# A change to a kernel

A Trainium2 kernel in Tile. Each change is traced through the code before it is run; then its result is given, and at the end why.

## The kernel

This version passes the check below. Parts that the changes do not touch are left out, as marked.

~~~python
import math
from contextlib import ExitStack, contextmanager
import concourse.bass as bass
import concourse.tile as tile
from concourse import mybir
from concourse.masks import make_identity
from concourse._compat import with_exitstack
F32 = mybir.dt.float32
F16 = mybir.dt.float16
I32 = mybir.dt.int32
AF = mybir.ActivationFunctionType
ALU = mybir.AluOpType
N = 625
E = 20000
D = 512
P = 125
NC = N // P
NT = E // P
G = 4
NG = NT // G
GE = G * P
KD = D // 128
R = 8
NB = 4
MUL = 128
HM = MUL // 2
EPS = 1e-5
# ... lines 28 to 40 stand in the diff
        ea4 = const.tile([P, NT, 4], F32, name="ea4")
        x_all = const.tile([128, NC, D], F32, name="x")
        x = x_all[:P]
        nc.sync.dma_start(dst_i, a["dst"])
        nc.sync.dma_start(src_i, a["src"])
        nc.scalar.dma_start(ew, a["edge_weight"])
        T = 128 // R
        et_r = x_all.rearrange("p c d -> p (c d)")[:, :E // T].bitcast(I32)
        et = a["edge_type_row"]
        nc.sync.dma_start(et_r, bass.AP(
            tensor=et.tensor, offset=et.offset, ap=[[E // T, T], [0, R], [1, E // T]]))
        et_r = et_r.rearrange("p (k e) -> p k e", e=P)
        comp = const.tile([128, 2, NB], F32, name="comp")
        for l in range(2):
            cl = a[f"L1_gnn_comp{l}"]
            nc.scalar.dma_start(comp[:, l, :], bass.AP(
                tensor=cl.tensor, offset=cl.offset, ap=[[0, T], [NB, R], [1, NB]]))
        tile_i = temp.tile([P, NT], I32, name="tile_i")
        nc.gpsimd.iota(tile_i, pattern=[[1, NT]], base=0, channel_multiplier=0)
        iota_i = temp.tile([P, N], I32, name="iota_i")
        nc.gpsimd.iota(iota_i, pattern=[[1, N]], base=0, channel_multiplier=0)
        src_no = temp.tile([P, NC, 128], I32, name="src_no")
        nc.gpsimd.iota(src_no, pattern=[[P, NC], [1, 128]], base=0, channel_multiplier=0)
        row_no = const.tile([128, 1], I32, name="row_no")
        nc.gpsimd.iota(row_no, pattern=[[1, 1]], base=-64, channel_multiplier=1)
        ident = const.tile([128, 128], F32, name="ident")
        make_identity(nc, ident)
        ones = const.tile([P, 1], F32, name="ones")
        nc.vector.memset(ones, 1.0)
        eps = const.tile([P, 1], F32, name="eps")
        nc.vector.memset(eps, EPS)
        two = const.tile([128, 1], F32, name="two")
        nc.vector.memset(two, 2.0)
        tile_f = temp.tile([P, NT], F32, name="tile_f")
        nc.vector.tensor_copy(tile_f, tile_i)
        iota_f = const.tile([P, N], F32, name="iota_f")
        nc.vector.tensor_copy(iota_f, iota_i)
        iota_s = const.tile([P, NC, 128], F16, name="iota_s")
        row = const.tile([128, 1], F32, name="row")
        nc.vector.tensor_copy(row, row_no)
        blk_i = temp.tile([128, T, R], I32, name="blk_i")
        nc.gpsimd.iota(blk_i, pattern=[[-R, T], [-1, R]], base=0, channel_multiplier=1)
        rel_i = temp.tile([128, T, R], I32, name="rel_i")
        nc.gpsimd.iota(rel_i, pattern=[[0, T], [1, R]], base=0, channel_multiplier=0)
        blk = temp.tile([128, T, R], F32, name="blk")
        nc.vector.tensor_copy(blk, blk_i)
        nc.vector.tensor_scalar(blk, blk, 0.0, None, op0=ALU.is_equal)
        rel = temp.tile([128, T, R], F32, name="rel")
        nc.vector.tensor_copy(rel, rel_i)
        nc.vector.tensor_mul(rel, rel, blk)
        rel_no = const.tile([128, 1], F32, name="rel_no")
# ... lines 92 to 112 stand in the diff
        n_far = nc.values_load(far, min_val=0, max_val=E)
    with tc.If(n_far < 1) as ordered:
        gnn_body(tc, a, out, locals_of(locals()), True)
    with ordered.Else():
        gnn_body(tc, a, out, locals_of(locals()), False)
def tiles_chunks(t, near):
    if not near:
        return list(range(NC))
    lo = max(0, math.ceil(t * PACE - SLACK))
    hi = min(N - 1, math.floor((t + 1) * PACE + SLACK))
    return list(range(lo // P, hi // P + 1))
@with_exitstack
# ... lines 125 to 131 stand in the diff
    dram = ctx.enter_context(tc.tile_pool(name=f"dram{sfx}", bufs=1, space=bass.MemoryType.DRAM))
    where = [tiles_chunks(t, near) for t in range(NT)]
    first_t = [min(t for t in range(NT) if c in where[t]) for c in range(NC)]
    last_t = [max(t for t in range(NT) if c in where[t]) for c in range(NC)]
    pools = {}
    @contextmanager
    def banks(name, n_ps):
        with tc.tile_pool(name=f"ps_{name}{sfx}", bufs=n_ps, space=bass.MemoryType.PSUM) as p, \
                tc.tile_pool(name=f"acc_{name}{sfx}", bufs=1, space=bass.MemoryType.PSUM) as q:
            pools.update(ps=p, acc=q)
            yield
    def ps(name):
        return pools["ps"].tile([128, 512], F32, tag="ps", name=name)
    def accs(name):
        return [pools["acc"].tile([P, D], F32, tag=f"acc{c}", name=f"{name}{c}") for c in range(NC)]
    def chunks(v):
        return v.rearrange("(c p) d -> p c d", p=128)
    def bcast(v, n, parts=P):
        return bass.AP(tensor=v.tensor, offset=v.offset, ap=[[0, parts], [1, n]])
    hT = node.tile([128, KD, N], F32, tag="hT", name="hT")
    ef_ap = a["edge_attr_8"]
    def load_rest():
        nc.sync.dma_start(x, a["x"].rearrange("(c p) d -> p c d", p=P))
        nc.sync.dma_start(ea4, a["edge_attr_4"])
    def norm_stats(c, keep=lambda i: i):
        stats = work.tile([P, 6], F32, tag="stats1", name="stats1", bufs=NC)
        mv = work.tile([P, 2], F32, tag="mv1", name="mv1", bufs=NC)
        rstd = work.tile([P, 1], F32, tag="rstd1", name="rstd1", bufs=NC)
        keep(nc.vector.bn_stats(stats, x[:, c, :]))
        keep(nc.vector.bn_aggr(mv, stats))
        nc.scalar.activation(rstd, mv[:, 1:2], AF.Sqrt, bias=eps)
        return mv, rstd
    def norm_relu(h, c, stats, keep=lambda i: i):
        mv, rstd = stats
        off = work.tile([P, 1], F32, tag="off1", name="off1", bufs=NC)
        keep(nc.vector.reciprocal(rstd, rstd))
        keep(nc.vector.scalar_tensor_tensor(off, mv[:, 0:1], -1.0, rstd, op0=ALU.mult, op1=ALU.mult))
        nc.scalar.activation(h[:, c, :], x[:, c, :], AF.Relu, bias=off, scale=rstd)
# ... lines 170 to 174 left out
    def transposed(dst, v, c):
        t = ps("tr")
        for k in range(KD):
            nc.tensor.transpose(t[:, k * P:(k + 1) * P], v[:, k * 128:(k + 1) * 128], ident[:P, :P])
        nc.scalar.copy(dst[:, :, c * P:(c + 1) * P],
                       t[:, :KD * P].rearrange("p (k n) -> p k n", k=KD))
    def one_hot(t, weighted=False):
        o = work.tile([P, N], F32, tag="oh", name="oh", bufs=4)
# ... lines 183 to 185 left out
        if weighted:
            nc.vector.tensor_scalar(o, iota_f[:, cols], dst_f[:, t:t + 1], ew[:, t:t + 1],
                                    op0=ALU.is_equal, op1=ALU.mult)
        else:
            nc.vector.tensor_scalar(o, iota_f[:, cols], dst_f[:, t:t + 1], None, op0=ALU.is_equal)
        return o
    def gather(table, idx, t, dst, **kw):
        return nc.gpsimd.indirect_dma_start(
            out=dst, out_offset=None, in_=table,
            in_offset=bass.IndirectOffsetOnAxis(ap=idx[:, t:t + 1], axis=0), **kw)
# ... lines 196 to 199 left out
    def mish(pool, dst, z, parts, cols):
        def tmp(name):
            return pool.tile([128, 512], F32, tag=name, name=name)[:parts, :cols]
# ... lines 203 to 205 left out
        nc.vector.scalar_tensor_tensor(n, u, 2.0, u, op0=ALU.add, op1=ALU.mult)
        nc.scalar.activation(r, n, AF.Ln, bias=two[:parts])
        nc.scalar.activation(r, r, AF.Exp, scale=-1.0)
        nc.vector.scalar_tensor_tensor(e, n, 2.0, r, op0=ALU.add, op1=ALU.mult)
        nc.gpsimd.tensor_mul(q, n, r)
        nc.vector.scalar_tensor_tensor(q, e, 2.0, q, op0=ALU.subtract, op1=ALU.mult)
        nc.vector.scalar_tensor_tensor(dst, q, -1.0, z, op0=ALU.mult, op1=ALU.mult)
    def store_x():
        nc.sync.dma_start(out.rearrange("(c p) d -> p c d", p=P), x)
    def layer0(wts):
        with tc.tile_pool(name="layer0", bufs=2) as lp:
            wbig = wts.tile([128, 16, D], F32, tag="big", name="w0", bufs=2)
            nc.sync.dma_start(wbig[:, :8, :], chunks(a["L0_gnn_W"]))
            b0 = lp.tile([P, D], F32, name="b0", bufs=1)
            nc.sync.dma_start(b0, bcast(a["L0_gnn_b"], D))
# ... lines 221 to 223 left out
            REST = N - 512
            cnt = accs("cnt")
            rest0, rest1 = ps("rest0"), ps("rest1")
            for t in range(NT):
                os_ = lp.tile([P, N], F16, tag="ohs", name="ohs", bufs=4)
                od = lp.tile([P, N], F16, tag="ohd", name="ohd", bufs=4)
                nc.vector.tensor_scalar(os_, iota_h, src_f[:, t:t + 1], None, op0=ALU.is_equal)
                nc.vector.tensor_scalar(od, iota_h, dst_f[:, t:t + 1], None, op0=ALU.is_equal)
                first, last = t == 0, t == NT - 1
                for c in range(NC):
                    w = os_[:, c * P:(c + 1) * P]
                    nc.tensor.matmul(cnt[c], w, od[:, :512], start=first, stop=last)
# ... lines 236 to 240 left out
            cm = lp.tile([P, NC, N], F32, name="cm", bufs=1)
            for c in range(NC):
                nc.scalar.copy(cm[:, c, :512], cnt[c])
# ... lines 244 to 246 left out
            for c in range(NC):
                for s in range(NC):
                    nc.tensor.matmul(pc[:P, c:c + 1], cm[:, s, c * P:(c + 1) * P], ones,
# ... lines 250 to 253 left out
            mT = lp.tile([128, KD, N], F32, tag="mT", name="mT", bufs=1)
            for c in range(NC):
# ... lines 256 to 262 left out
                nc.vector.tensor_add(x[:, c, :], x[:, c, :], b0)
# ... lines 264 to 270 left out
    def layer1(wts):
        with tc.tile_pool(name="layer1", bufs=2) as lp:
            def relational(l, final):
# ... lines 274 to 277 left out
                comp = lp.tile([128, R * NB], F32, tag="comp", name="comp")
                nc.sync.dma_start(comp, bcast(a[f"L1_gnn_comp{l}"], R * NB, 128))
                bias = lp.tile([P, D], F32, tag="bias1", name="bias1")
                nc.sync.dma_start(bias, bcast(a[f"L1_gnn_bias{l}"], D))
                table = dram.tile([R * N, D], F32, tag=f"rel{l}", name=f"rel{l}")
                for r in range(R):
                    wr = lp.tile([128, KD * D], F32, tag="wr", name="wr")
                    for b in range(NB):
                        bb = basis[:, b * KD:(b + 1) * KD, :].rearrange("p k d -> p (k d)")
                        co = comp[:, r * NB + b:r * NB + b + 1]
                        if b == 0:
                            nc.vector.tensor_scalar_mul(wr, bb, co)
                        else:
                            nc.vector.scalar_tensor_tensor(wr, bb, co, wr, op0=ALU.mult, op1=ALU.add)
                    st = lp.tile([P, NC, D], F32, tag="st", name="st")
                    for c in range(NC):
                        p = ps("rel")
                        for k in range(KD):
                            nc.tensor.matmul(p[:P, :], hT[:, k, c * P:(c + 1) * P], wr[:, k * D:(k + 1) * D],
                                             start=k == 0, stop=k == KD - 1)
                        nc.scalar.copy(st[:, c, :], p[:P, :])
                    nc.sync.dma_start(table[r * N:(r + 1) * N, :].rearrange("(c p) d -> p c d", p=P), st)
                acc = accs(f"agg{l}")
                for c in range(NC):
                    for k in range(KD):
                        nc.tensor.matmul(acc[c], hT[:, k, c * P:(c + 1) * P], loop[:, k, :],
                                         start=k == 0, stop=False)
                for t in range(NT):
                    m = lp.tile([P, D], F32, tag="gath", name="gath", bufs=8)
                    gather(table, row_i, t, m)
                    scatter(acc, t, one_hot(t, weighted=True), m, seeded=True)
                for c in range(NC):
                    if final:
                        nc.vector.tensor_add(x[:, c, :], x[:, c, :], bias)
                        nc.vector.tensor_add(x[:, c, :], acc[c], x[:, c, :])
                    else:
                        nc.vector.tensor_add(h[:, c, :], acc[c], bias)
                        nc.vector.tensor_scalar_max(h[:, c, :], h[:, c, :], 0.0)
                        transposed(hT, h[:, c, :], c)
            h = pre_norm()
            for c in range(NC):
                transposed(hT, h[:, c, :], c)
            relational(0, False)
# ... lines 321 to 334 stand in the diff
                    K = NT // T
# ... lines 336 to 342 stand in the diff
                    ew_k = ew.rearrange("p (t k) -> p k t", k=K)
                    keep = tc.keep_in_program_order
# ... lines 345 to 356 stand in the diff
                            q0 = i * NQ + (i > 0)
                            v = by_k[:, ks, :, q0:q0 + NQ]
# ... lines 359 to 404 stand in the diff
                        if s == NS // 2:
                            h = node.tile([P, NC, D], F32, tag="h", name="h")
                            stats = [norm_stats(c, keep) for c in range(NC)]
                        if s == NS // 2 + 1:
                            for c in range(NC):
                                norm_relu(h, c, stats[c], keep)
                with tc.tile_pool(name="layer0n", bufs=2) as lp, banks("z", 8):
                    w0 = [lp.tile([128, KD, D], F32, name=f"w0{i}", bufs=1) for i in range(2)]
                    for i in range(2):
                        nc.sync.dma_start(w0[i], chunks(a["L0_gnn_W"][i * D:(i + 1) * D, :]))
                    b0 = lp.tile([P, D], F32, name="b0", bufs=1)
                    nc.sync.dma_start(b0, bcast(a["L0_gnn_b"], D))
                    for c in range(NC):
                        transposed(hT, h[:, c, :], c)
                        nc.vector.tensor_add(x[:, c, :], x[:, c, :], b0)
                    pc = ps("pc")
                    for c in range(NC):
                        for s in range(NC):
                            nc.tensor.matmul(pc[:P, c:c + 1], cnt[:, s, c * P:(c + 1) * P], ones,
                                             start=s == 0, stop=s == NC - 1)
                    rc = lp.tile([P, NC], F32, tag="rc", name="rc")
                    nc.vector.tensor_scalar_max(rc, pc[:P, :NC], 1.0)
                    nc.vector.reciprocal(rc, rc)
                    sT = lp.tile([128, KD, N], F32, name="sT", bufs=1)
                    for f in range(KD):
                        for n0, n1 in ((0, 512), (512, N)):
                            p = ps("nsum")
                            for s in range(NC):
                                nc.tensor.matmul(p[:, :n1 - n0], h[:, s, f * 128:(f + 1) * 128],
                                                 cnt[:, s, n0:n1], start=s == 0, stop=s == NC - 1)
                            nc.scalar.copy(sT[:, f, n0:n1], p[:, :n1 - n0])
                    for c in range(NC):
                        for i, v in enumerate((hT, sT)):
                            p = ps("l0")
                            for k in range(KD):
                                nc.tensor.matmul(p[:P, :], v[:, k, c * P:(c + 1) * P], w0[i][:, k, :],
# ... lines 441 to 443 left out
                            else:
                                nc.vector.scalar_tensor_tensor(x[:, c, :], p[:P, :], rc[:, c:c + 1], x[:, c, :],
                                                               op0=ALU.mult, op1=ALU.add)
            with tc.tile_pool(name="layer1n", bufs=1) as lp, banks("y", 3):
# ... lines 448 to 450 left out
                for l in range(2):
# ... lines 452 to 467 left out
                    for s in range(NC + 1):
                        if s < NC:
                            hbs[s] = lp.tile([P, NB, D], F32, tag="hb", name="hb", bufs=2)
                            for b in range(NB):
# ... lines 472 to 477 left out
                                else:
                                    nc.scalar.copy(hbs[s][:, b, :], p[:P, :])
                        if s > 0:
                            hb = hbs.pop(s - 1)
                            if l == 1 and s == NC:
                                h = node.tile([P, NC, D], F32, tag="h", name="h")
                                tab = dram.tile([N, D], F32, tag="up", name="up")
                            for c in range(NC):
                                for b in range(NB):
                                    nc.tensor.matmul(acc[c], adj[:, s - 1, l * NB + b, c * P:(c + 1) * P],
# ... lines 488 to 499 left out
    def layer2():
        with tc.tile_pool(name="layer2", bufs=2) as lp:
# ... lines 502 to 522 left out
            s4 = SILU_2MOM / math.sqrt(64.0)
            nc.vector.tensor_scalar_mul(w4[:, :, :3, :], w4[:, :, :3, :], s4)
            nc.vector.tensor_scalar_mul(w4[:, :, 3, :], w4[:, :, 3, :], s4 / math.sqrt(3.0))
            h = pre_norm()
            tabs = [dram.tile([N, 4 * HM], F32, tag=f"up{hf}", name=f"up{hf}") for hf in range(2)]
            for c in range(NC):
                t = ps("tr2")
                hv = h[:, c, MUL:].rearrange("p (u m) -> p m u", m=3)
                nc.tensor.transpose(t[:, :P], h[:, c, :MUL], ident[:P, :P])
                for m in range(3):
                    nc.tensor.transpose(t[:, (1 + m) * P:(2 + m) * P], hv[:, m, :], ident[:P, :P])
                nc.scalar.copy(hT[:, :, c * P:(c + 1) * P],
# ... lines 535 to 540 left out
                nc.scalar.activation(st, p[:P, :].rearrange("p (k h u) -> p h k u", k=4, h=2), AF.Copy,
                                     scale=1.0 / math.sqrt(MUL))
# ... lines 543 to 546 left out
            def radial(g):
                ef = lp.tile([8, GE], F32, tag="ef", name="ef", bufs=3)
                nc.sync.dma_start(ef, a["edge_attr_8"][:, g * GE:(g + 1) * GE])
                v, scale = ef, 1.0 / math.sqrt(8.0)
# ... lines 551 to 560 left out
            mT = node.tile([128, KD, N], F32, tag="h", name="mT2")
            for hf in range(2):
                acc = accs(f"msg{hf}")
                for g in range(NG):
                    t0 = g * G
                    gt = lp.tile([P, G, 4, HM], F32, tag="gup", name="gup", bufs=3)
                    for j in range(G):
                        gather(tabs[hf], src_i, t0 + j, gt[:, j].rearrange("p k u -> p (k u)"))
# ... lines 569 to 573 left out
                    for i in range(G // 2):
# ... lines 575 to 581 left out
                        nc.scalar.copy(w[:, 2 * i:2 * i + 2].rearrange("p j k u -> p (j k u)"), p[:P, :])
                    y = ea4[:, t0:t0 + G, :]
                    y0 = y[:, :, 0:1, None].to_broadcast([P, G, 2, HM])
                    y1 = y[:, :, 1:4, None].to_broadcast([P, G, 3, HM])
# ... lines 586 to 591 left out
                    nc.vector.tensor_mul(msg[:, :, 1:4, 1, :],
                                         wy[:, :, 1:2, :].to_broadcast([P, G, 3, HM]), gt[:, :, 1:4, :])
                    nc.vector.tensor_mul(q, w[:, :, 1, :], gt[:, :, 0, :])
                    nc.vector.tensor_mul(msg[:, :, 1:4, 0, :],
                                         q[:, :, None, :].to_broadcast([P, G, 3, HM]), y1)
# ... lines 597 to 600 left out
                    for j in range(G):
                        t = t0 + j
# ... lines 603 to 608 left out
            so = 1.0 / (math.sqrt(2.0 * MUL) * 10.0)
            for c in range(NC):
# ... lines 611 to 615 left out
                nc.vector.scalar_tensor_tensor(x[:, c, :MUL], p[:P, :MUL], so, x[:, c, :MUL],
                                               op0=ALU.mult, op1=ALU.add)
                xv = x[:, c, MUL:].rearrange("p (v m) -> p m v", m=3)
                nc.vector.scalar_tensor_tensor(xv, p[:P, MUL:].rearrange("p (m v) -> p m v", m=3), so, xv,
                                               op0=ALU.mult, op1=ALU.add)
    def layer2_weights(pool):
# ... lines 622 to 640 left out
        s4 = SILU_2MOM / math.sqrt(64.0)
        nc.vector.tensor_scalar_mul(w4[:, :3, :], w4[:, :3, :], s4)
        nc.vector.tensor_scalar_mul(w4[:, 3, :], w4[:, 3, :], s4 / math.sqrt(3.0))
        return w_up, w1, w2, w3, w4, w_out, s4, e0
    def ef_of(s, i):
        e = s * 2 * GE + i * P
        return bass.AP(tensor=ef_ap.tensor, offset=ef_ap.offset + e, ap=[[E, 8], [2 * P, G], [1, P]])
    def table_rows(h, c, w_up, tab, bank):
# ... lines 649 to 651 left out
        nc.tensor.transpose(t[:, :P], h[:, c, :MUL], ident[:P, :P])
        for m in range(3):
            nc.tensor.transpose(t[:, (1 + m) * P:(2 + m) * P], hv[:, m, :], ident[:P, :P])
        nc.scalar.copy(hT[:, :, cs], t[:, :4 * P].rearrange("p (k n) -> p k n", k=4))
# ... lines 656 to 659 left out
        nc.scalar.activation(h[:, c, :], p[:P, :], AF.Copy, scale=1.0 / math.sqrt(MUL))
        nc.scalar.dma_start(tab[cs, :], h[:, c, :])
    def layer2_near(w2s, w1ab, wm3a, uh, h, tab, loads):
        W = 32
        NS = NT // (2 * G)
        with tc.tile_pool(name="layer2n", bufs=2) as lp, \
                tc.tile_pool(name="ps2n", bufs=1, space=bass.MemoryType.PSUM) as pp:
            def ps2(name):
                return pp.tile([128, 512], F32, tag="ps", name=name, bufs=2)
            def bank(name):
                return pp.tile([128, 512], F32, tag="tpw", name=name, bufs=4)
            w_up, w1, w2, w3, w4, w_out, s4, e0 = w2s
            hid = {}
            def radial(q, i):
# ... lines 674 to 685 left out
                p = [ps2("mlp") for _ in range(2)]
# ... lines 687 to 693 left out
                for r in range(2):
                    nc.scalar.activation(hid[q][r], p[r][:, :GE], AF.Silu, scale=s4 if i else 1.0 / math.sqrt(8.0))
            for c in range(NC - 2, NC):
                table_rows(h, c, w_up, tab, bank)
            mT = lp.tile([128, 8, N], F32, name="mT2", bufs=1)
            nc.gpsimd.memset(mT, 0.0)
            got, sums, ohs, msgs = {}, {}, {}, {}
            def base_of(g):
                return min(max(math.ceil(g * G * PACE - SLACK), 0), N - W)
            def rows(s):
                got[s] = []
                for j in range(2 * G):
                    got[s].append(lp.tile([P, D], F32, tag="gup", name="gup", bufs=12))
                    gather(tab, src_i, s * 2 * G + j, got[s][-1])
            def hots(s, step):
                ts = slice(s * 2 * G, (s + 1) * 2 * G)
                if step < 2:
                    if step == 0:
                        ohs[s] = (lp.tile([P, 2 * G, 4, W], F32, tag="ohy", name="ohy"),
                                  lp.tile([P, 2 * G, W], F32, tag="eq", name="eq"))
                    g = 2 * s + step
                    b = base_of(g)
                    nc.vector.tensor_tensor(ohs[s][1][:, step * G:(step + 1) * G, :],
                                            iota_f[:, None, b:b + W].to_broadcast([P, G, W]),
                                            dst_f[:, g * G:(g + 1) * G, None].to_broadcast([P, G, W]),
                                            op=ALU.is_equal)
                else:
                    oh, eq = ohs[s]
                    q = slice(2 * step - 4, 2 * step - 2)
                    nc.vector.tensor_mul(oh[:, :, q, :], eq[:, :, None, :].to_broadcast([P, 2 * G, 2, W]),
                                         ea4[:, ts, q, None].to_broadcast([P, 2 * G, 2, W]))
            def product(s, i):
                for r in range(2):
                    rws = slice(r * 64, (r + 1) * 64)
                    p = pp.tile([128, 512], F32, tag="tpw", name="tpw", bufs=4)
# ... lines 729 to 731 left out
                    g = got[s][2 * i + r].rearrange("p (k u) -> p k u", u=MUL)
                    m = lp.tile([P, 2, 4, MUL], F32, tag="msg", name="msg", bufs=7)
                    nc.vector.tensor_mul(m[:, :, 0, :], pv[:, 0:2, :],
                                         g[:, 0:1, :].to_broadcast([P, 2, MUL]))
                    nc.vector.tensor_mul(m[:, :, 1:, :], pv[:, 2:4, None, :].to_broadcast([P, 2, 3, MUL]),
                                         g[:, None, 1:, :].to_broadcast([P, 2, 3, MUL]))
                    msgs[s, 2 * i + r] = m
            def scatter2(s, i):
                g = 2 * s + i // 2
                if i % 2 == 0:
                    sums[g] = pp.tile([128, 3 * MUL], F32, tag="sum", name="sum", bufs=2)
                A = sums[g]
                for j in (2 * i, 2 * i + 1):
                    m, oh = msgs.pop((s, j)), ohs[s][0]
                    done = set()
                    def add(r, c, q, v):
                        nc.tensor.matmul(A[r * W:(r + 1) * W, c * MUL:c * MUL + v.shape[1]], oh[:, j, q, :], v,
                                         start=j % G == 0 and r not in done, stop=j % G == G - 1,
                                         skip_group_check=True, tile_position=(0, r * W))
                        done.add(r)
                    add(0, 0, 0, m[:, 0, 0:3, :].rearrange("p k u -> p (k u)"))
                    add(1, 0, 0, m[:, 0, 3, :])
                    add(2, 0, 2, m[:, 1, 0, :])
                    add(3, 0, 1, m[:, 1, 1, :])
                    add(1, 1, 1, m[:, 1, 0, :])
                    add(2, 1, 3, m[:, 1, 0, :])
                    add(3, 0, 2, m[:, 1, 2, :])
                    add(3, 0, 3, m[:, 1, 3, :])
            def evict(g):
                v = lp.tile([128, 3 * MUL], F32, tag="sv", name="sv")
                for n, c in ((128, 0), (96, 1), (32, 2)):
                    nc.scalar.copy(v[:n, c * MUL:(c + 1) * MUL], sums[g][:n, c * MUL:(c + 1) * MUL])
                sums[g] = v
            def collect(g):
# ... lines 766 to 768 left out
                for n, c in ((128, 0), (96, 1), (32, 2)):
                    nc.tensor.transpose(t[:, o:o + n], v[:n, c * MUL:(c + 1) * MUL], ident[:n, :n])
                    o += n
                b = base_of(g)
                nc.vector.tensor_add(mT[:, :, b:b + W], t[:, :o].rearrange("p (k n) -> p k n", n=W),
                                     mT[:, :, b:b + W])
            last_of = [max(g for g in range(NG) if base_of(g) < (c + 1) * P) for c in range(NC)]
            so = 1.0 / (math.sqrt(2.0 * MUL) * 10.0)
            order = ((0, 3), (5, 4), (2, 7), (6, 1))
            h3 = node.tile([P, NC, D], F32, tag="h", name="h3")
            tabs = [dram.tile([N, D], F32, tag=v, name=v) for v in ("xs", "xd")]
# ... lines 780 to 787 left out
            def nodes(c, step):
                cs = slice(c * P, (c + 1) * P)
                if step == 0:
# ... lines 791 to 795 left out
                    nc.vector.scalar_tensor_tensor(x[:, c, :MUL], p[:P, :MUL], so, x[:, c, :MUL],
                                                   op0=ALU.mult, op1=ALU.add)
                    xv = x[:, c, MUL:].rearrange("p (v m) -> p m v", m=3)
                    nc.vector.scalar_tensor_tensor(xv, p[:P, MUL:].rearrange("p (m v) -> p m v", m=3), so, xv,
                                                   op0=ALU.mult, op1=ALU.add)
# ... lines 801 to 803 left out
                elif step == 2:
                    p = bank("tr3")
                    for k in range(KD):
                        nc.tensor.transpose(p[:, k * P:(k + 1) * P], h3[:, c, k * 128:(k + 1) * 128],
                                            ident[:P, :P])
                    nc.scalar.copy(hT[:, :, cs], p[:, :KD * P].rearrange("p (k n) -> p k n", k=KD))
                else:
# ... lines 811 to 815 left out
                    nc.scalar.copy(st3[:, i, :], p[:P, :])
                    nc.scalar.dma_start(tabs[i][cs, :], st3[:, i, :])
            pairs = [(s, j) for s in range(NS) for j in range(G)]
# ... lines 819 to 822 left out
            for q in range(4):
                hots(0, q)
            LAG = 2
            for i in range(len(pairs) + LAG + 2):
                if i < len(pairs):
# ... lines 828 to 830 left out
                    if 2 <= 2 * q < NS - 2 and step in (1, 3, 5):
                        radial(q + 1, step // 2)
                    if s + 1 < NS:
                        if j == 0:
                            rows(s + 1)
                        hots(s + 1, j)
# ... lines 837 to 858 left out
    def normalized(dst, v):
# ... lines 860 to 865 left out
        nc.scalar.activation(rstd, mv[:, :, 1], AF.Sqrt, bias=eps)
        (nc.vector.reciprocal(rstd, rstd))
        for c in range(NC):
            (nc.vector.tensor_scalar(dst[:, c, :], v[:, c, :], mv[:, c, 0:1], rstd[:, c:c + 1],
                                         op0=ALU.subtract, op1=ALU.mult))
    def layer3(wts):
        with tc.tile_pool(name="layer3", bufs=2) as lp:
# ... lines 873 to 882 left out
            xs = dram.tile([N, D], F32, tag="xs", name="xs")
            xd = dram.tile([N, D], F32, tag="xd", name="xd")
            for i, tab in enumerate((xs, xd)):
                st = lp.tile([P, NC, D], F32, tag="st", name="st3", bufs=1)
                for c in range(NC):
# ... lines 888 to 891 left out
                    if i == 0:
                        nc.scalar.copy(st[:, c, :], p[:P, :])
# ... lines 894 to 901 left out
            def rows(g):
# ... lines 903 to 906 left out
                for j in range(G):
# ... lines 908 to 910 left out
                    gather(xs, src_i, t, a_s)
                    gather(xd, dst_i, t, a_d)
# ... lines 913 to 915 left out
            def first(g, f):
# ... lines 917 to 919 left out
                for j in range(G):
                    nc.tensor.matmul(p[:, j * P:(j + 1) * P], gs[j][:, f * 128:(f + 1) * 128],
                                     ident[:P, :P], start=False, stop=j == G - 1)
# ... lines 923 to 950 left out
            sent(NT - 1, m)
            mT = lp.tile([128, KD, N], F32, tag="zT", name="aT")
# ... lines 953 to 956 left out
            uT = lp.tile([128, KD, N], F32, tag="zT", name="uT")
# ... lines 958 to 979 left out
    def layer3_near(wts, wm2, own, h_tabs, uh):
        keep = tc.keep_in_program_order
        with tc.tile_pool(name="layer3n", bufs=2) as lp, banks("c", 6):
# ... lines 983 to 986 left out
            W = 32
            def base_of(g):
                return min(max(math.ceil(g * G * PACE - SLACK), 0), N - W)
            mT = node.tile([128, KD, N], F32, tag="hT", name="aT")
# ... lines 991 to 1007 left out
            dn = [dn[64:, g, :GE].bitcast(I32) for g in range(NW)]
            def rows(g):
# ... lines 1010 to 1012 left out
                if g < NW:
                    base = min(max(math.floor(g * G * PACE) - 24, 0), N - 64)
                    keep(nc.sync.dma_start(wx[g][:64, :], a["L3_gnn_W1"][2 * D:, :]))
                    keep(nc.sync.dma_start(wx[g][64:, :], xd[base:base + 64, :]))
                    keep(nc.sync.dma_start(dn[g], bcast(a["dst_row"][0, ge], GE, 64)))
                    keep(nc.vector.tensor_scalar(rt[64:, :], dn[g], float(base), row[64:, :],
                                                 op0=ALU.subtract, op1=ALU.is_equal))
# ... lines 1020 to 1022 left out
                for j in range(G):
                    gs.append(lp.tile([P, D], F32, tag="gath", name="g_s", bufs=12))
                    keep(gather(xs, src_i, g * G + j, gs[-1]))
                edges[g] = rt, gs
            def rows_added(g):
                for j in range(G):
                    keep(gather(xd, dst_i, g * G + j, edges[g][1][j], compute_op=ALU.add))
            def bounded(v, parts, cols, tag, bufs):
                u = lp.tile([128, width.get(tag, cols)], F32, tag=tag, name=tag, bufs=bufs)[:parts, :cols]
# ... lines 1032 to 1041 left out
            def times_quotient(v, e):
                n = lp.tile([128, G * D], F32, tag="um", name="n", bufs=1)[:v.shape[0], :v.shape[1]]
                keep(nc.vector.scalar_tensor_tensor(n, e, 2.0, e, op0=ALU.add, op1=ALU.mult))
# ... lines 1045 to 1050 left out
            def first(g):
                rt, gs = edges.pop(g)
                z = lp.tile([128, KD, GE], F32, tag="z", name="z", bufs=3)
                parts = ((0, 1), (2, 3)) if g == 0 else (range(G),)
                zv = flat(z).rearrange("p (a f e) -> p a f e", a=len(parts), f=KD)
                zs[g] = zv
                for n, js in enumerate(parts):
                    cols = slice(js[0] * P, (js[-1] + 1) * P)
                    ne = len(js) * P
                    pf = [ps("z1") for _ in range(KD)]
                    for f in range(KD):
                        half = slice(f % 2 * 64, f % 2 * 64 + 64) if g >= NW else slice(0, 128)
                        w = w1c if g >= NW else wx[g]
                        nc.tensor.matmul(pf[f][:, :ne], w[half, f * 128:(f + 1) * 128], rt[half, cols],
                                         start=True, stop=False)
                    for f in range(KD):
                        fs = slice(f * 128, (f + 1) * 128)
                        for i, j in enumerate(js):
                            nc.tensor.matmul(pf[f][:, i * P:(i + 1) * P], gs[j][:, fs], ident[:P, :P],
                                             start=False, stop=j == js[-1], is_transpose=True)
                        keep(nc.vector.tensor_scalar(zv[:, n, f, :], pf[f][:, :ne], b1[:, f:f + 1], None,
                                                     op0=ALU.add))
# ... lines 1073 to 1086 left out
            def sent(g):
# ... lines 1088 to 1092 left out
                base = base_of(g)
                acc[g] = pools["acc"].tile([128, 128], F32, tag="acc", name="agg3", bufs=2)
                o = work.tile([P, G, W], F32, tag="oh", name="oh")
                nc.vector.tensor_tensor(o, iota_f[:, None, base:base + W].to_broadcast([P, G, W]),
                                        dst_f[:, g * G:(g + 1) * G, None].to_broadcast([P, G, W]),
                                        op=ALU.is_equal)
                for j in range(G):
                    for i in range(KD):
                        nc.tensor.matmul(acc[g][i * W:(i + 1) * W, :], o[:, j, :],
                                         m[:, j, i * 128:(i + 1) * 128], start=j == 0, stop=j == G - 1,
                                         skip_group_check=True, tile_position=(0, i * W))
# ... lines 1104 to 1106 left out
            def collected(g):
                base = base_of(g)
                t = ps("trs")
                nc.tensor.transpose(t[:, :128], acc.pop(g), ident)
                keep(nc.vector.tensor_add(mT[:, :, base:base + W],
                                          t[:, :128].rearrange("p (f n) -> p f n", n=W),
                                          mT[:, :, base:base + W]))
# ... lines 1114 to 1125 left out
            def update_turn(c):
                u = nodes.pop(c)
                t = ps("tr")
                for k in range(KD):
                    nc.tensor.transpose(t[:, k * P:(k + 1) * P], u[:, k * 128:(k + 1) * 128], ident[:P, :P])
# ... lines 1131 to 1150 left out
            def update_root(c):
                y, mv, rstd = nodes[c]
                keep(nc.scalar.activation(rstd, mv[:, 1:2], AF.Sqrt, bias=eps))
            def update_end(c):
# ... lines 1155 to 1157 left out
                for i in range(n):
# ... lines 1159 to 1161 left out
                    keep(nc.vector.scalar_tensor_tensor(x[:, c, cols], y[:, cols], rstd, x[:, c, cols],
                                                        op0=ALU.mult, op1=ALU.add))
# ... lines 1164 to 1236 left out
    if near:
        wts2 = ctx.enter_context(tc.tile_pool(name="wts2", bufs=1))
        w2s, h2, tab2 = layers01_near(wts2)
    else:
        load_rest()
        row_i = node.tile([P, NT], I32, name="row_i")
        iota_h = node.tile([P, N], F16, name="iota_h")
        nc.vector.tensor_copy(iota_h, iota_f)
        et_i = node.tile([P, NT], I32, name="et_i")
        nc.sync.dma_start(et_i, a["edge_type_8"])
        et_f = node.tile([P, NT], F32, name="et_f")
        nc.vector.tensor_copy(et_f, et_i)
        nc.vector.scalar_tensor_tensor(row_i, et_f, float(N), src_f, op0=ALU.mult, op1=ALU.add)
        with banks("a", 3), tc.tile_pool(name="wts01", bufs=2) as wts:
            layer0(wts)
            layer1(wts)
    with tc.tile_pool(name="wts3", bufs=1) as wts:
# ... lines 1254 to 1283 left out
def kernel(**inputs):
# ... lines 1285 to 1287 left out
    def rows_first(v):
        return np.ascontiguousarray(np.swapaxes(v.reshape((NT, P) + v.shape[1:]), 0, 1))
    nc = bacc.Bacc("TRN2", target_bir_lowering=False, num_devices=1)
    arrays, args = {}, {}
    for name, v in inputs.items():
        v = np.asarray(v)
        if name in ("src", "dst", "edge_type_8", "edge_weight", "edge_attr_4"):
            v = rows_first(v)
        elif name in ("edge_attr_8", "edge_attr_64", "L0_gnn_W"):
            v = v.T
        if name == "dst":
# ... lines 1299 to 1309 left out
    out = nc.dram_tensor("out_x", (N, D), F32, kind="ExternalOutput").ap()
# ... lines 1311 to 1314 left out
~~~

## The check

Each version is built for the chip and then run in the instruction-level simulator with its race detector on. The run must end, and the outputs must be finite and agree with the reference within bounds. A version can fail by a data race, a semaphore race, a deadlock, NaN or inf, wrong values, a read of memory that it has not written, or a refusal by the build. The simulator fills memory that was never written with NaN and refuses most reads of bytes that still belong to an earlier tile. Tile gives a tile its slot at its first write; tiles of one tag take their slots in the order in which the code first writes them, while other ready work may be reordered; a deadlock over slots is found when the kernel is built.

## Change 1, to the kernel above

~~~diff
--- before.py
+++ after.py
@@ -28,13 +28,19 @@
 SILU_2MOM = 1.679177
 PACE = P * N / E
 SLACK = 8
+NS = NT // (2 * G)
+STEP = 4
+WT = 12
+WS = (2 * G - 1) * STEP + WT
 def locals_of(v):
-    return [v[k] for k in "src_i dst_i src_f dst_f ew ea4 x iota_f ident ones eps two row iota_s rel_no mine et_r comp".split()]
+    return [v[k] for k in ("src_i dst_i src_f dst_f ew ea4 x iota_f ident ones eps two row iota_s rel_no mine et_r comp rel "
+                           "base_i").split()]
 @with_exitstack
 def tile_gnn(ctx: ExitStack, tc: tile.TileContext, a: dict, out: bass.AP):
     nc = tc.nc
     const = ctx.enter_context(tc.tile_pool(name="const", bufs=1))
-    with tc.tile_pool(name="temp", bufs=1) as temp:
+    with tc.tile_pool(name="temp", bufs=1) as temp, \
+            tc.tile_pool(name="flag", bufs=1, space=bass.MemoryType.PSUM) as flag:
         src_i = const.tile([P, NT], I32, name="src_i")
         dst_i = const.tile([P, NT], I32, name="dst_i")
         ew = const.tile([P, NT], F32, name="ew")
@@ -92,21 +98,45 @@
         nc.vector.reduce_sum(rel_no, rel.rearrange("p t r -> p (t r)"), axis=mybir.AxisListType.X)
         mine = const.tile([128, T], F32, name="mine")
         nc.vector.reduce_sum(mine, blk, axis=mybir.AxisListType.X)
+        top = temp.tile([P, 128], F32, name="top")
+        nc.vector.memset(top, 0.0)
+        nc.vector.memset(top[0:1, :], 1.0)
+        step_i = temp.tile([P, NS, 2 * G], I32, name="step_i")
+        nc.gpsimd.iota(step_i, pattern=[[0, NS], [STEP, 2 * G]], base=0, channel_multiplier=0)
+        step_f = temp.tile([P, NS, 2 * G], F32, name="step_f")
+        nc.vector.tensor_copy(step_f, step_i)
+        nc.vector.tensor_scalar(step_f[:, 0, :], step_f[:, 0, :], -float(STEP), 0.0, op0=ALU.add, op1=ALU.max)
+        nc.vector.tensor_scalar(step_f[:, NS - 1, :], step_f[:, NS - 1, :], float(STEP), float(WS - WT),
+                                op0=ALU.add, op1=ALU.min)
         dst_f = const.tile([P, NT], F32, name="dst_f")
         nc.vector.tensor_copy(dst_f, dst_i)
+        by_s = dst_f.rearrange("p (s j) -> p s j", j=2 * G)
+        rel = x_all.rearrange("p c d -> p (c d)")[:P, -NT:].rearrange("p (s j) -> p s j", j=2 * G)
+        base_i = const.tile([1, NS], I32, name="base_i")
+        base_f = temp.tile([128, NS], F32, name="base_f")
+        pb = flag.tile([128, 512], F32, name="pb")
+        nc.tensor.matmul(pb[:, :NS], top, by_s[:, :, G], start=True, stop=True)
+        nc.vector.tensor_sub(rel, by_s, step_f)
         off = temp.tile([P, NT], F32, name="off")
         nc.vector.scalar_tensor_tensor(off, tile_f, -PACE, dst_f, op0=ALU.mult, op1=ALU.add)
         out_lo = temp.tile([P, NT], F32, name="out_lo")
         nc.vector.tensor_scalar(out_lo, off, -float(SLACK), None, op0=ALU.is_lt)
         nc.vector.tensor_scalar(off, off, PACE + SLACK, None, op0=ALU.is_gt)
         nc.vector.tensor_add(off, off, out_lo)
+        nc.vector.tensor_scalar(base_f, pb[:, :NS], -float(STEP * G + (WT - STEP) // 2), 0.0,
+                                op0=ALU.add, op1=ALU.max)
+        nc.vector.tensor_scalar_min(base_f, base_f, float(N - WS))
+        nc.vector.tensor_copy(base_i, base_f[:1, :])
+        nc.vector.tensor_sub(rel, rel, base_f[:P, :, None].to_broadcast([P, NS, 2 * G]))
+        flat_rel = rel.rearrange("p s j -> p (s j)")
+        nc.vector.scalar_tensor_tensor(off, flat_rel, 0.0, off, op0=ALU.is_lt, op1=ALU.add)
+        nc.vector.scalar_tensor_tensor(off, flat_rel, WT - 1.0, off, op0=ALU.is_gt, op1=ALU.add)
         n_out = const.tile([P, 1], F32, name="n_out")
         nc.vector.reduce_sum(n_out, off, axis=mybir.AxisListType.X)
         far = const.tile([1, 1], I32, name="far")
-        with tc.tile_pool(name="flag", bufs=1, space=bass.MemoryType.PSUM) as fp:
-            pf = fp.tile([128, 512], F32, name="pf")
-            nc.tensor.matmul(pf[:1, :1], n_out, ones, start=True, stop=True)
-            nc.vector.tensor_copy(far, pf[:1, :1])
+        pf = flag.tile([128, 512], F32, name="pf")
+        nc.tensor.matmul(pf[:1, :1], n_out, ones, start=True, stop=True)
+        nc.vector.tensor_copy(far, pf[:1, :1])
         src_f = const.tile([P, NT], F32, name="src_f")
         nc.vector.tensor_copy(src_f, src_i)
         nc.vector.tensor_copy(iota_s, src_no)
@@ -125,7 +155,7 @@
 def gnn_body(ctx: ExitStack, tc: tile.TileContext, a: dict, out: bass.AP, consts, near: bool):
     nc = tc.nc
     (src_i, dst_i, src_f, dst_f, ew, ea4, x, iota_f, ident, ones, eps, two, row, iota_s, rel_no,
-     mine, et_r, comp) = consts
+     mine, et_r, comp, rel, base_i) = consts
     sfx = "n" if near else "g"
     node = ctx.enter_context(tc.tile_pool(name=f"node{sfx}", bufs=1))
     work = ctx.enter_context(tc.tile_pool(name=f"work{sfx}", bufs=2))
@@ -321,14 +351,13 @@
             relational(1, True)
     def layers01_near(wts2):
         NQ = 2 * NB
-        W = 20
-        NS = NT // (2 * G)
         BF16 = mybir.dt.bfloat16
-        low = [min(max(math.ceil(t * PACE - SLACK), 0), N - W) for t in range(NT)]
         with tc.tile_pool(name="adjacency", bufs=1) as bp:
             adj = bp.tile([P, NC, NQ, N], F32, name="adj")
+            nc.gpsimd.memset(adj, 0.0)
             with tc.tile_pool(name="counts", bufs=1) as cp:
                 cnt = cp.tile([P, NC, N], F32, name="cnt")
+                nc.gpsimd.memset(cnt, 0.0)
                 with tc.tile_pool(name="build", bufs=2) as lp, \
                         tc.tile_pool(name="ps_build", bufs=8, space=bass.MemoryType.PSUM) as pp:
                     T = 128 // R
@@ -336,7 +365,6 @@
                     cd = lp.tile([128, T, NQ], F32, name="cd", bufs=1)
                     nc.vector.tensor_mul(cd, mine[:, :, None].to_broadcast([128, T, NQ]),
                                          comp.rearrange("p l b -> p (l b)")[:, None, :].to_broadcast([128, T, NQ]))
-                    oh_r = lp.tile([128, K, P], F32, name="oh_r", bufs=1)
                     parts = lp.tile([P, NT, 3 * NQ + 1], BF16, name="parts", bufs=1)
                     nc.gpsimd.memset(parts[:, :, NQ:NQ + 1], 1.0)
                     by_k = parts.rearrange("p (t k) q -> p k t q", k=K)
@@ -345,12 +373,13 @@
                     def coefficients(k0):
                         ks = slice(k0, min(k0 + 4, K))
                         n = ks.stop - k0
-                        keep(nc.vector.tensor_scalar(oh_r[:, ks, :], et_r[:, ks, :], rel_no, None,
+                        oh_r = lp.tile([128, 4, P], F32, tag="oh_r", name="oh_r")
+                        keep(nc.vector.tensor_scalar(oh_r[:, :n, :], et_r[:, ks, :], rel_no, None,
                                                      op0=ALU.is_equal))
                         p = pp.tile([128, 4, T, NQ], F32, tag="q", name="pco")
                         for k in range(n):
-                            nc.tensor.matmul(p[:P, k], oh_r[:, k0 + k, :], cd, start=True, stop=True)
-                        co = lp.tile([P, 4, T, NQ], F32, tag="co", name="co")[:, :n]
+                            nc.tensor.matmul(p[:P, k], oh_r[:, k, :], cd, start=True, stop=True)
+                        co = lp.tile([P, 4, T, NQ], F32, tag="co", name="co", bufs=1)[:, :n]
                         keep(nc.vector.tensor_mul(co, p[:P, :n],
                                                   ew_k[:, ks, :, None].to_broadcast([P, n, T, NQ])))
                         for i in range(3):
@@ -359,46 +388,46 @@
                             keep(nc.vector.tensor_copy(v, co))
                             if i < 2:
                                 keep(nc.vector.tensor_sub(co, co, v))
+                    flat_rel = rel.rearrange("p s j -> p (s j)")
+                    eq = lp.tile([P, NT, WT], BF16, name="eq", bufs=1)
+                    def hots(t0, t1):
+                        keep(nc.vector.tensor_tensor(
+                            eq[:, t0:t1, :], iota_f[:, None, :WT].to_broadcast([P, t1 - t0, WT]),
+                            flat_rel[:, t0:t1, None].to_broadcast([P, t1 - t0, WT]), op=ALU.is_equal))
+                    hots(0, G)
                     coefficients(0)
-                    end = 0
                     for s in range(NS):
-                        b0 = low[s * 2 * G]
-                        wd = low[(s + 1) * 2 * G - 1] + W - b0
-                        q = [pp.tile([128, NQ + 1, 48], F32, tag="q", name="q") for _ in range(NC)]
+                        q = [pp.tile([128, NQ + 1, WS], F32, tag="q", name="q") for _ in range(NC)]
                         for i in range(2):
-                            eq = lp.tile([P, G, W], BF16, tag="eq", name="eq")
-                            rh = lp.tile([P, G, 3 * NQ + 1, W], BF16, tag="rh", name="rh", bufs=3)
+                            rh = lp.tile([P, G, 3 * NQ + 1, WT], BF16, tag="rh", name="rh", bufs=3)
                             t0 = (2 * s + i) * G
-                            for j in range(G):
-                                nc.vector.tensor_scalar(eq[:, j, :], iota_f[:, low[t0 + j]:low[t0 + j] + W],
-                                                        dst_f[:, t0 + j:t0 + j + 1], None, op0=ALU.is_equal)
                             keep(nc.vector.tensor_mul(
-                                rh, eq[:, :, None, :].to_broadcast([P, G, 3 * NQ + 1, W]),
-                                parts[:, t0:t0 + G, :, None]
-                                .to_broadcast([P, G, 3 * NQ + 1, W])))
+                                rh, eq[:, t0:t0 + G, None, :].to_broadcast([P, G, 3 * NQ + 1, WT]),
+                                parts[:, t0:t0 + G, :, None].to_broadcast([P, G, 3 * NQ + 1, WT])))
                             if s == 0:
+                                hots(*((G, 2 * G), (2 * G, NT))[i])
                                 coefficients(4 + 4 * i)
                             for j in range(G):
                                 t = t0 + j
-                                os_ = lp.tile([P, NC, 128], BF16, tag="ohs", name="ohs", bufs=6)
+                                os_ = lp.tile([P, NC, 128], BF16, tag="ohs", name="ohs", bufs=5)
                                 nc.vector.tensor_scalar(os_, iota_s, src_f[:, t:t + 1], None, op0=ALU.is_equal)
-                                o = low[t] - b0
+                                o = min(max((i * G + j + (s == NS - 1) - (s == 0)) * STEP, 0), WS - WT)
                                 for c in range(NC):
                                     for k in range(3):
                                         q0, n = k * NQ + (k > 0), NQ + (k == 0)
-                                        nc.tensor.matmul(q[c][:, :n, o:o + W], os_[:, c, :],
+                                        nc.tensor.matmul(q[c][:, :n, o:o + WT], os_[:, c, :],
                                                          rh[:, j, q0:q0 + n, :],
                                                          start=i + j + k == 0,
                                                          stop=i == 1 and j == G - 1 and k == 2,
                                                          skip_group_check=True)
-                        old = max(end - b0, 0)
+                        got = lp.tile([P, NC, NQ + 1, WS], F32, tag="got", name="got", bufs=2)
                         for c in range(NC):
-                            for dst, v in ((adj[:, c, :, b0:b0 + wd], q[c][:P, :NQ, :wd]),
-                                           (cnt[:, c, None, b0:b0 + wd], q[c][:P, NQ:, :wd])):
-                                if old:
-                                    nc.vector.tensor_add(dst[:, :, :old], v[:, :, :old], dst[:, :, :old])
-                                nc.scalar.copy(dst[:, :, old:], v[:, :, old:])
-                        end = b0 + wd
+                            nc.scalar.copy(got[:, c], q[c][:P])
+                        at = nc.values_load(base_i[:1, s:s + 1], engines=(mybir.EngineType.Pool,),
+                                            min_val=0, max_val=N - WS)
+                        for dst, v in ((adj[:, :, :, bass.ds(at, WS)], got[:, :, :NQ, :]),
+                                       (cnt[:, :, bass.ds(at, WS)], got[:, :, NQ, :])):
+                            nc.gpsimd.tensor_add(dst, v, dst)
                         if s == 0:
                             load_rest()
                             w2s = layer2_weights(wts2)
~~~

### Trace

1. The hunks in order.
 - Constants: `NS` = 160 // 8 = 20, `STEP` = 4, `WT` = 12, `WS` = 7·4 + 12 = 40. `locals_of` gains `rel` and `base_i`. The PSUM pool `flag` is opened beside `temp`.
 - Prologue: new tiles `top`, `step_i`, `step_f`, `base_i`, `base_f` and `pb`. `rel` is rebound to the last 160 columns of `x_all`. `off` gets two more tests, and `pf` moves into `flag`.
 - `gnn_body` unpacks the two extra names.
 - `layers01_near`: `W` and `low` are gone, and `adj` and `cnt` get memsets on GpSimd. `oh_r` becomes a rotating 4-block tile and `co` has one buffer.
 - Build loop: `eq` covers all tiles, `rh` is 12 wide, `ohs` has 5 buffers, `q` is `[128, 9, 40]`. A new tile `got` takes whole copies of `q`, and GpSimd adds it at a register offset.

2. The overlay `rel`. `x_all` has 5·512 = 2560 floats per partition. `et_r` takes the first E // T = 20000 // 16 = 1250 of them, and `rel` takes 2400 to 2559, so the two are disjoint. The earlier `rel` of `temp` is last read by `reduce_sum(rel_no, ...)`, before the rebinding. The later writer is `load_rest()`, which loads `x`. In the near branch it comes after `hots(0, G)`, `hots(4, 8)` and `hots(8, 160)`, which are all the reads of `rel`. Tile tracks write-after-read, so `load_rest` waits for them. In the general branch `rel` is not read.

3. The window base. `matmul(pb[:, :NS], top, by_s[:, :, G])` has K = 125, M = 128, N = 20. Only row 0 of `top` is one, so every partition of `pb` gets the dst of edge 0 of tile 8s + 4. The output is fp32 within one bank. The base is that value minus (16 + 4) = 20, clamped to [0, 585]. `base_f` is read at `[:1, :]` and `[:P]` after being written on 128 partitions. The copy to int32 is of whole numbers.

4. Do the host-side offsets `o` match `step_f`?
 - Middle s: `step_f` is 4j, and `o` is (i·4 + j)·4 for j in 0..3, the same.
 - s = 0: `step_f` is max(4j − 4, 0), and `o` is max((j − 1)·4, 0).
 - s = 19: min(4j + 4, 28) on both sides.

 Edges whose `rel` falls outside 0..11 add to `off`, make `n_far` positive and select the other branch. The arithmetic of placement agrees.

5. Which columns of `q` are written? Each matmul writes `q[c][:, :n, o:o + WT]`, and for k = 0 n is 9, so all 9 rows are covered in the columns named.
 - Middle s, for example 10: o = 0, 4, 8, 12, 16, 20, 24, 28. The union is columns 0 to 39, complete.
 - s = 0: o = 0, 0, 4, 8, 12, 16, 20, 24. The last window ends at 24 + 12 = 36, so columns 36 to 39 of all 9 rows are not written.
 - s = 19: o = 4, 8, 12, 16, 20, 24, 28, 28. The first window begins at 4, so columns 0 to 3 are not written.

6. Which columns of `q` are read? `nc.scalar.copy(got[:, c], q[c][:P])` takes `[125, 9, 40]`, all 40 columns, at every s. The old code read `v[:, :, :old]` and `v[:, :, old:]` of slices bounded by `wd`. That was exactly `low[last] + W - b0`, the end of the last written window, so it never read past a written column.

7. Does anything else fill columns 36 to 39 at s = 0? `start=i + j + k == 0` is set on one matmul per bank. The Trainium skill's PSUM page says a first matmul clears the written bits over the bank, not the data, so the flag puts no zeros there. No memset of `q` is printed, and the diff shows the loop from the tile call to the copy without a gap. The new memsets go to `top`, `adj` and `cnt`, in SBUF.

8. What do those bytes hold? The pool `ps_build` has 8 slots for tag `q`. `coefficients(0)` takes the first for `pco`, and the five `q` tiles of s = 0 take others. Those slots hold at most old `pb`/`pf` data in a few low columns. Row r, column 36 of `q` lies at element 40r + 36, and nothing in the near branch wrote those banks before. The copy therefore reads PSUM not written for this tile: NaN fill or bytes of an earlier tile. If it went on, `tensor_add` would put NaN into `adj` columns 36 to 39 of the base-0 window.

9. Can a nonzero base at s = 0 avoid this? No: `o` is fixed in Python, and the copy is before the add. The fault is met whenever the near branch runs, which is the branch intended for the drawn inputs.

10. Dynamic adds. `adj[:, :, :, bass.ds(at, WS)]` is `[125, 5, 8, 40]` against `got[:, :, :NQ, :]` of the same shape. `cnt[:, :, ds]` is `[125, 5, 40]` against `got[:, :, NQ, :]`. All operands are in SBUF, as GpSimd needs, and at + 40 ≤ 625. Successive adds touch the same partitions on the same core, with tile dependencies besides. How registers are allocated for 20 loads on Pool is not shown.

11. Space. Old build tiles that changed: 5000 + 4096 + 320 + 12000 + 7680 = 29096 bytes. New: 4000 + 2048 + 3840 + 7200 + 6400 + 14400 = 37888. The growth is 8792 bytes per partition. Together with `adj` at 100000 and `cnt` at 12500 it may be tight, but the sizes in `layer2_weights` are left out, so no total can be formed.

12. PSUM room. `q` is 9·40·4 = 1440 bytes, one bank, and `pco` is 2048 bytes, one bank. `flag` closes with `temp`, before the `If`, so 8 banks are free for `ps_build`.

13. Ranking. The unwritten columns read at s = 0 (and 0 to 3 at s = 19) are certain on every schedule of the near branch, and are met at the first `got` copy, before any output is formed. Space and registers stay open but unproven. The forecast is a refused or NaN read of never-written PSUM, reported as an uninitialised read; NaN in the outputs is the second form it could take.

Verdict before the run: it reads memory that it has not written, or goes out of bounds (chance of passing: 7 in 100).

### Result

The version read memory that it had not written, or went out of bounds.

~~~text
RuntimeError: Attempt to read data for psum tensor q_218 (id: 4) accessed memory that's partially uninitialized
~~~

## Trying a fix

Steps 5 to 7 already find it: `q_218` is one of the `q` tiles, and "partially uninitialized" fits the four unwritten columns under `nc.scalar.copy(got[:, c], q[c][:P])`. The message gives no s, so both ends, s = 0 and s = 19, are mended.

~~~diff
--- before.py
+++ after.py
@@ -422,6 +422,12 @@
                                                          skip_group_check=True)
                         got = lp.tile([P, NC, NQ + 1, WS], F32, tag="got", name="got", bufs=2)
+                        lo = STEP if s == NS - 1 else 0
+                        hi = WS - STEP if s == 0 else WS
+                        if lo > 0:
+                            nc.gpsimd.memset(got[:, :, :, :lo], 0.0)
+                        if hi < WS:
+                            nc.gpsimd.memset(got[:, :, :, hi:], 0.0)
                         for c in range(NC):
-                            nc.scalar.copy(got[:, c], q[c][:P])
+                            nc.scalar.copy(got[:, c, :, lo:hi], q[c][:P, :, lo:hi])
                         at = nc.values_load(base_i[:1, s:s + 1], engines=(mybir.EngineType.Pool,),
                                             min_val=0, max_val=N - WS)
~~~

The copy now reads columns 0 to 35 at s = 0 and 4 to 39 at s = 19, all written by matmuls. The other four columns of `got` are zero, so the 40-wide add keeps its shape and changes nothing there. No space is added. The remaining risk is a fault hidden behind the first read, most likely in the adds at a register offset or in later left-out code. Chance of passing: 80 in 100.

The patched version passed the check.

The run confirms that the unwritten columns were the fault, and no further fault showed in the simulator; the patched version was not run on a chip. The patch cures it: nothing unwritten is read, and the four zeroed columns add nothing to `adj` or `cnt`. It gives up no part of the change, only adding two memsets on GpSimd. The mends at s = 0 and s = 19 were tested together, so neither is proven alone.

## Why change 1 failed

The deciding rule, that PSUM that was not written may as a rule not be read, comes from the check. Before the change the width `wd`, taken from the last window's end, bounded every copy, and a window's width covered the steps between windows.

A chip would be harmed (not run): the Trainium skill's PSUM page says that a first matmul clears bits, not data, and that nothing resets data within a process. Stale values would then be added to `adj` and `cnt`, which later matmuls use.

The trace in hindsight. Step 5 decided it, with its recount of the written columns at both ends; steps 6 and 7 closed the two ways out, a narrower read and a fill. Step 11's sums recount to 29096 and 37888 bytes. Its doubt over space rested on left-out lines, and step 10's over registers on an allocation that is not shown; since the failing version reached a run and the patched version passed, both are settled for the build.

To carry over. When an accumulator is copied out whole where its used width was copied before, union the written windows of every trip, and look first at the first and last, where clamped offsets can leave columns that no matmul writes.
